# A change to a kernel

A Trainium2 kernel in raw Bass. Each change is traced through the code before it is run; then its result is given, and at the end why.

## The inputs

From the reference program:

~~~python
kernel_name = 'mk_gps_d2_gnn_r8_0c73e1'
~~~

The reference program's inputs, by name, type and shape:

~~~text
x: float32 [6250, 256]
src: int32 [200000]
dst: int32 [200000]
L0_gnn_W: float32 [256, 64]
L0_gnn_b: float32 [64]
L0_gnn_a_src: float32 [4, 64]
L0_gnn_a_dst: float32 [4, 64]
L0_mix_w_qkv: float32 [768, 256, 5]
L0_mix_bn_gamma: float32 [768]
L0_mix_bn_beta: float32 [768]
L0_mix_w_dw: float32 [768, 1, 5]
L0_mix_w_pw: float32 [768, 32, 1]
L0_mix_w_res: float32 [256, 512, 1]
L0_mix_b_res: float32 [256]
L0_ffn_Wg: float32 [256, 8]
L0_ffn_bg: float32 [8]
L0_ffn_bias: float32 [8]
L0_ffn_W1: float32 [8, 256, 512]
L0_ffn_b1: float32 [8, 512]
L0_ffn_W2: float32 [8, 512, 256]
L0_ffn_b2: float32 [8, 256]
L1_gnn_W: float32 [256, 256]
L1_gnn_attn_fc: float32 [4, 128]
L1_gnn_ln_gamma: float32 [256]
L1_gnn_ln_beta: float32 [256]
L1_gnn_ffn_w: float32 [256, 256]
L1_gnn_ffn_b: float32 [256]
L1_mix_Wqkv: float32 [256, 768]
L1_mix_Wproj: float32 [256, 256]
L1_mix_bproj: float32 [256]
L1_mix_ln_g: float32 [256]
L1_mix_ln_b: float32 [256]
L1_mix_Wg1: float32 [256, 64]
L1_mix_bg1: float32 [64]
L1_mix_Wg2: float32 [64, 256]
L1_mix_bg2: float32 [256]
L1_ffn_Wr: float32 [256, 8]
L1_ffn_br: float32 [8]
L1_ffn_W1: float32 [8, 256, 256]
L1_ffn_b1: float32 [8, 256]
L1_ffn_g1: float32 [8, 256]
L1_ffn_be1: float32 [8, 256]
L1_ffn_m1: float32 [8, 256]
L1_ffn_v1: float32 [8, 256]
L1_ffn_W2: float32 [8, 256, 256]
L1_ffn_b2: float32 [8, 256]
L1_ffn_g2: float32 [8, 256]
L1_ffn_be2: float32 [8, 256]
L1_ffn_m2: float32 [8, 256]
L1_ffn_v2: float32 [8, 256]
L1_ffn_Wo: float32 [8, 256, 256]
L1_ffn_bo: float32 [8, 256]
~~~

## The kernel

This version passes the check below. Parts that the changes do not touch are left out, as marked.

~~~python
import itertools
import math
import numpy as np
import concourse.bass as bass
from concourse import mybir
from contextlib import ExitStack, contextmanager
F32 = mybir.dt.float32
BF16 = mybir.dt.bfloat16
I32 = mybir.dt.int32
U32 = mybir.dt.uint32
ALU = mybir.AluOpType
ACT = mybir.ActivationFunctionType
AX = mybir.AxisListType
ds = bass.ds
P = 128
N = 6250
NT = -(-N // P)
LAST = N - (NT - 1) * P
# ... lines 19 to 21 left out
EJ = EC + 1
KT = 8
STEP_RING = 4
SPREAD_RING = 2
PAIR_STEPS = -(-EJ // KT)
# ... lines 27 to 36 stand in the diff
HALF2 = NTP // 2
AW = 260
BIG = 1.0e30
HEADROOM = 60.0
# ... lines 41 to 45 left out
class Chain:
# ... lines 47 to 57 left out
    def end(self):
        assert self.turn is None or self.n == self.per, (self.n, self.per)
# ... lines 60 to 83 left out
def stage_constants(nc, g, ctx):
    def sb(name, shape, dt=F32):
        return ctx.enter_context(nc.sbuf_tensor(name, shape, dt))
    g.iota_row = sb("iota_row", [P, P])
    g.lane = sb("lane", [P, 1])
    g.ident = sb("ident", [P, P])
    g.before = sb("before", [P, P])
# ... lines 91 to 94 left out
    with stage(nc) as own:
        made = own.enter_context(semaphore(nc, "iotas_made"))
        chain = own.enter_context(semaphore(nc, "const_chain"))
        with nc.Block() as block:
# ... lines 99 to 106 left out
            def _(dve):
                dve.wait_ge(made, 3)
                nc.vector.tensor_scalar(g.ident[:, :], g.iota_row[:, :], g.lane[:, :], None, ALU.is_equal)
                nc.vector.tensor_scalar(g.ident_h[:, :], g.iota_row[:, :], g.lane[:, :], None, ALU.is_equal)
                nc.vector.memset(g.never[:, :], -BIG)
                nc.vector.tensor_scalar(g.before[:, :], g.iota_row[:, :], g.lane[:, :], None, ALU.is_gt)
KEY_BASE = 0x40000000
COL_BITS = 13
# ... lines 115 to 120 stand in the diff
    M = 6
    PART = 10
    XS = 4
    SUMS, SQUARES, ROOT, LENGTH, LOG, FIRST, TILES_AT, LAST_SLOT = 0, 7, 14, 16, 18, 20, 22, 42
# ... lines 125 to 130 left out
    def enter(self, own):
# ... lines 132 to 144 left out
        self.ps_x = own.enter_context(nc.psum_tensor("ps_x0", [P, 512], F32))
        self.ps_r = own.enter_context(nc.psum_tensor("ps_r0", [P, 512], F32))
        self.ps_c = own.enter_context(nc.psum_tensor("ps_moment", [P, 2, 512], F32))
# ... lines 148 to 209 left out
    def scalar(self, act, s):
# ... lines 211 to 247 left out
        if self.TILES_AT <= s < self.LAST_SLOT:
            for i in self.tiles(s):
                if i + 1 < NTP:
                    norm(i + 1)
                if i < NTP:
                    act.wait_ge(self.turned, i + 1)
                    nc.scalar.copy(g.xt[:, :, i * P:(i + 1) * P], self.ps_x[:, 0:D].rearrange("p (c n) -> p c n", c=2)).then_inc(self.staged, 1)
# ... lines 255 to 257 left out
    def tensor(self, pe, s):
# ... lines 259 to 269 left out
        if self.TILES_AT <= s < self.LAST_SLOT:
            for i in self.tiles(s):
                if i < NTP:
# ... lines 273 to 275 left out
                    for c in range(2):
                        last = nc.tensor.transpose(self.ps_x[:, c * P:(c + 1) * P], self.xs[:, i % self.XS, c * P:(c + 1) * P], g.ident[:, :])
                    last.then_inc(self.turned, 1)
                if i >= 1:
# ... lines 280 to 288 left out
                    if t < NT:
                        rows = LAST if t == NT - 1 else P
# ... lines 291 to 293 left out
                        for c in range(2):
                            last = nc.tensor.matmul(self.ps_c[:, c, 0:D + 1], self.shifted[0:rows, t % 2, c * P:(c + 1) * P],
                                                    self.shifted[0:rows, t % 2, :], start=(t == 0), stop=(t == NT - 1))
                        last.then_inc(self.covered, 1)
    def vector(self, dve, s):
        nc, g = self.nc, self.g
        n, f, inv_f, q, lo, hi, small, scl, rstd = self.n, self.f, self.inv_f, self.q, self.lo, self.hi, self.small, self.scl, self.rstd
        if s == 2:
            dve.wait_ge(self.loaded, 80)
            nc.vector.tensor_copy(self.eye_a[:, 0:64], g.ident[0:64, 0:64]).then_inc(self.wide, 1)
# ... lines 304 to 347 left out
def stage_sort(nc, g, x, src, dst, guest):
# ... lines 349 to 366 left out
    with stage(nc) as own:
# ... lines 368 to 373 left out
        keys = [sb("keys_a", [P, SORTED]), sb("keys_b", [P, SORTED])]
        junk = sb("below_sign", [P, 2, 2 * PAIRS], BF16)
# ... lines 376 to 380 left out
        start_i = sb("start_i", [P, SINGLES], I32)
        odd_i = sb("odd_i", [P, SINGLES], I32)
        tile_of = sb("start_tile", [P, SINGLES])
        odd = sb("start_odd", [P, SINGLES])
        single_no = sb("single_no", [P, SINGLES])
        lane_of = sb("group_lane", [P, GROUPS])
        tile_hot = sb("tile_hot_s", [P, GROUPS, SINGLES])
        block_of = sb("block_of", [P, ENTRIES])
        end_col = sb("end_col", [NT, 1])
        own_pad = sb("own_pad_row", [P, 1])
        pair_no = sb("pair_no", [NT, PAIRS])
        past = junk[0:NT, 1, :].bitcast(F32)
        turned_keys = (dsts[:, 0:12 * P].bitcast(F32), junk[:, 0, 0:2 * P].bitcast(F32))
        ps = own.enter_context(nc.psum_tensor("ps_keys", [P, 4, 512], F32))
        rows_t = srcs[:, 0:GROUPS * P // 2].bitcast(BF16).rearrange("p (q n) -> p q n", n=P)
        list_turned, list_kept, list_out, listed = sem("list_turned"), sem("list_kept"), sem("list_out"), sem("listed")
        key_turned, key_kept, fetched, hot_made = sem("key_turned"), sem("key_kept"), sem("singles_fetched"), sem("start_hot_made")
        guest.enter(own)
        ps_a, ps_t, ps_b = guest.ps_r, guest.ps_x, guest.ps_c
# ... lines 400 to 406 left out
        at = [0, 0]
# ... lines 408 to 411 left out
        with nc.allow_non_contiguous_dma(reason="small columns"), nc.Block() as block:
            @block.sync
            def _(sp):
                sp.wait_ge(cleared, 2)
                sp.dma_start(srcs[:, 0:EC], src[0:EC * P].rearrange("(p j) -> p j", p=P)).then_inc(loaded, 16)
                sp.dma_start(dsts[:, 0:EC], dst[0:EC * P].rearrange("(p j) -> p j", p=P)).then_inc(loaded, 16)
                sp.dma_start(srcs[0:ER, EC:EJ], src[EC * P:E].rearrange("(p j) -> p j", j=1)).then_inc(loaded, 16)
# ... lines 419 to 430 stand in the diff
                nc.gpsimd.iota(edge_of[:, :], pattern=[[-P, NT]], base=1 - P, channel_multiplier=0,
                               allow_small_or_imprecise_dtypes=True).then_inc(iotas, 1)
                nc.gpsimd.iota(lane_i[:, :], pattern=[[0, 1]], base=0, channel_multiplier=1).then_inc(iotas, 1)
                nc.gpsimd.iota(single_no[:, :], pattern=[[1, SINGLES]], base=0, channel_multiplier=0,
# ... lines 435 to 437 left out
                nc.gpsimd.iota(pair_no[:, :], pattern=[[2 * P, PAIRS]], base=P - 1, channel_multiplier=0,
# ... lines 439 to 442 left out
            def _(act):
# ... lines 444 to 451 left out
                for n, (what, k, _) in enumerate(steps):
                    for h in range(2):
                        to = keys[now[h]]
                        for c, (g0, g1) in enumerate(CHUNKS[h]):
                            lo, hi = g0 * P, g1 * P
                            act.wait_ge(turned[h], 2 * n + c + 1)
                            of = ps[:, 2 * h + c, 0:hi - lo]
                            if what == "plain":
                                last = nc.scalar.copy(to[:, lo:hi], of)
                            elif k < 13:
                                v = to[:, lo:hi].rearrange("p (h f l) -> p h f l", f=4, l=1 << (k - 7))
                                u = of.rearrange("p (h f l) -> p h f l", f=4, l=1 << (k - 7))
                                nc.scalar.copy(v[:, :, 0:4:3, :], u[:, :, 0:4:3, :])
# ... lines 465 to 470 left out
                        now[h] = (now[h] + length + 1) % 2
                        guest.scalar(act, 2 * n + h)
                for c, (g0, g1) in enumerate(LISTS):
# ... lines 474 to 483 stand in the diff
                    pe.wait_ge(done[h], n + 1)
                    for c, (g0, g1) in enumerate(CHUNKS[h]):
                        for q in range(g0, g1):
                            last = nc.tensor.transpose(ps[:, 2 * h + c, (q - g0) * P:(q - g0 + 1) * P],
                                                       keys[of][:, q * P:(q + 1) * P], g.ident[:, :])
                        last.then_inc(turned[h], 1)
                now = [0, 0]
                for n, (what, k, _) in enumerate(steps):
                    for h in range(2):
# ... lines 493 to 498 left out
                        if n == 0 and h == 1:
                            pe.wait_ge(ends, 1)
                            nc.tensor.transpose(ps_t[0:NT, 0:P], cum[:, :], g.ident[:, :]).then_inc(ends_t, 1)
                        if n == 2 and h == 0:
                            pe.wait_ge(past_ready, 1)
                            for c in range(2):
                                last = nc.tensor.matmul(ps_b[:, c, 0:PAIRS // 2], g.ones[0:NT, :],
                                                        past[:, c * (PAIRS // 2):(c + 1) * (PAIRS // 2)], start=True, stop=True)
# ... lines 507 to 510 left out
                for h in range(2):
                    pe.wait_ge(done[h], len(steps) + 1)
                    for c in (2 * h, 2 * h + 1):
                        g0, g1 = LISTS[c]
                        for q in range(g0, g1):
                            last = nc.tensor.transpose(ps[:, c, (q - g0) * P:(q - g0 + 1) * P], keys[now[h]][:, q * P:(q + 1) * P], g.ident[:, :])
                        last.then_inc(key_turned, 1)
                    for c in (2 * h, 2 * h + 1):
                        pe.wait_ge(key_kept, c + 1)
                        for q in range(*LISTS[c]):
# ... lines 521 to 531 stand in the diff
                link = Chain(dve, chain)
                sgn = parity[:, 0:1]
                now = [0, 0]
                phase = [0, 0]
# ... lines 536 to 562 left out
                assert len(run_levels) % 2 == 0
                def run_level(h, i):
                    (lo, hi), (k, bit), (of, to) = SPANS[h], run_levels[i], (keys[i % 2], keys[1 - i % 2])
# ... lines 566 to 581 left out
                def merge(h, bits):
                    lo, hi = SPANS[h]
                    for bit in bits:
                        link(exchange(keys[now[h]], keys[1 - now[h]], lo, hi, bit))
# ... lines 586 to 592 left out
                def entry_blocks(s):
                    if s == 2:
                        dve.wait_ge(ends_t, 1)
                        link(nc.vector.tensor_copy(end_col[:, :], ps_t[0:NT, 0:1]))
# ... lines 597 to 603 stand in the diff
                def list_edges(lo, hi, key, part, down):
                    row, edge = part.bitcast(I32), key.bitcast(I32)
                    col, loc = g.col_idx[:, lo:hi], g.row_loc[:, lo:hi]
                    nc.vector.tensor_single_scalar(col, edge, (1 << COL_BITS) - 1, ALU.bitwise_and)
# ... lines 608 to 614 stand in the diff
                        link(nc.vector.tensor_tensor(two, two, down.unsqueeze(2).to_broadcast([P, (hi - lo) // 2, 2]), ALU.add))
                    link(nc.vector.scalar_tensor_tensor(part, loc, float(1 - P), loc, ALU.add, ALU.mult))
                    link(nc.vector.tensor_scalar(part, part, float(P), own_pad[:, 0:1], ALU.mult, ALU.min))
                    link(nc.vector.tensor_tensor(col, col, part, ALU.max))
# ... lines 619 to 621 left out
                def real_keys(lo, hi):
                    a, b = keys[0][:, lo:hi].bitcast(I32), keys[1][:, lo:hi].bitcast(I32)
                    link(nc.vector.tensor_scalar(a, srcs[:, lo:hi], COL_BITS, KEY_BASE, ALU.logical_shift_left, ALU.bitwise_or))
                    link(nc.vector.tensor_tensor(b, a, dsts[:, lo:hi], ALU.bitwise_or))
                def sign_keys(lo, hi):
                    link(nc.vector.tensor_scalar(keys[0][:, lo:hi], keys[1][:, lo:hi], sgn, None, ALU.mult))
# ... lines 628 to 636 left out
                link(nc.vector.memset(keys[1][:, EJ:SORTED].bitcast(I32), LAST_KEY))
# ... lines 638 to 640 left out
                link(nc.vector.tensor_scalar(cum[:, :], ps_a[:, 0:NT], -0.5, 0.5 * P * EJ, ALU.mult, ALU.add))
                dve.sem_inc(ends, 1)
                link(nc.vector.tensor_copy(start_i[:, :], cum[:, 0:SINGLES]))
                link(nc.vector.tensor_single_scalar(start_i[:, :], start_i[:, :], 7, ALU.logical_shift_right))
# ... lines 645 to 651 stand in the diff
                    if k == TOP:
                        ready(0)
                        ready(1)
                        of, to = keys[now[0]], keys[1 - now[0]]
# ... lines 656 to 668 left out
                        for h in range(2):
                            ready(h)
                            merge(h, reversed(range(7)))
# ... lines 672 to 683 stand in the diff
    ENDING = STEPS - (TURNS - 1) * STEP_RING
    VW = width - 4
    PARTS = 3
# ... lines 687 to 689 left out
    with stage(nc) as own:
# ... lines 691 to 694 left out
        got = sb("got", [P, STEP_RING, KT, width])
        st_idx = sb("st_idx", [P, STEP_RING, KT], I32)
        spread = sb("spread", [P, SPREAD_RING, KT * P], BF16)
        hot = sb("hot", [P, 2, KT, P])
        hot_t = sb("hot_t", [P, 2, KT, P], BF16)
        weighted = sb("weighted", [P, 2, KT, AW])
        z = sb("z", [P, KT, 4])
        z2 = sb("z2", [P, KT, 4])
        row_score = sb("row_score", [P, KT, SC])
# ... lines 704 to 708 left out
        weights = ps_w[:, 0:KT * 4].rearrange("p (k c) -> p k c", c=4)
        SP = PARTS * SC
        scores = ps_s[:, 0:KT * SP].rearrange("p (k a) -> p k a", a=SP)
        BEHIND = KT * SP
        count_to = ps_s[:, BEHIND:BEHIND + P]
        high, peak = (ps_s[:, BEHIND + P + k * KT * 4:BEHIND + P + (k + 1) * KT * 4].rearrange("p (k c) -> p k c", c=4) for k in range(2))
# ... lines 715 to 719 left out
        gathered = [sem(f"gathered{r}") for r in range(STEP_RING)]
        last_in = [sem(f"last_in{r}") for r in range(STEP_RING)]
        guest.enter(own)
        block = own.enter_context(nc.Block())
        def blocks_of(pair, count, engine):
            _, values = nc.values_load_multi_w_load_instructions(
                g.pair_block[0:1, ds(pair, count)], engines=(engine,), min_val=0, max_val=NT - 1,
                skip_runtime_bounds_check_because="stage_sort bounds every block number by NT - 1 before it is listed")
            return values
        def later(turn, r, by):
            return turn + (r + by) // STEP_RING, (r + by) % STEP_RING
        def exists(last, r, by):
            return not last or r + by < ENDING
# ... lines 733 to 743 stand in the diff
            return range(entries(i) // 2, entries(i))
        def all_turns(eng, one_turn):
            guest.phase = "first"
            one_turn(0, True, False)
            for lo, hi, guest.phase in guest.spans:
# ... lines 749 to 756 left out
        def _(pool):
            def gather(turn, r, first):
                j = turn * STEP_RING + r
                pool.wait_ge(idx_staged, j + 1)
                if not first:
                    pool.wait_ge(scaled, j - (STEP_RING - 1))
                if not first or r > 1:
                    t, q = (turn, r - 2) if r > 1 else (turn - 1, STEP_RING + r - 2)
                    pool.wait_ge(gathered[q], t * (16 * (KT - 1)) + 16 * (KT - 1))
                pool.nop(nofuse=True)
                for k in range(KT):
                    pool.indirect_dma_start(got[:, r, k, :], None, table,
                                            bass.IndirectOffsetOnAxis(ap=st_idx[:, r, k:k + 1], axis=0))\
                        .then_inc(gathered[r] if k < KT - 1 else last_in[r], 16)
            for r in range(STEP_RING):
                gather(0, r, True)
            assert (TURNS - 2) % AT_ONCE == 0
            with pool.Fori(0, (TURNS - 2) // AT_ONCE) as n:
                for k in range(AT_ONCE):
                    for r in range(STEP_RING):
# ... lines 777 to 780 left out
        def _(sp):
            def load(turn, r, first):
                i = turn * STEP_RING + r
                if not (first and r < SPREAD_RING):
                    sp.wait_ge(hot_t_ready, i - (SPREAD_RING - 1))
                sp.dma_start(spread[:, r % SPREAD_RING, :], row_list[ds(i, 1), :].to_broadcast([P, KT * P])).then_inc(spread_in[r % SPREAD_RING], 16)
# ... lines 787 to 792 left out
        def _(act):
            def stage_idx(turn, r):
                nc.scalar.copy(st_idx[:, r, :], g.col_idx[:, ds((turn * STEP_RING + r) * KT, KT)]).then_inc(idx_staged, 1)
            def weigh(turn, r, first):
                i = turn * STEP_RING + r
# ... lines 798 to 802 left out
            def one_turn(turn, first, last):
                for r in steps_of(last):
                    if not isinstance(turn, int) or (turn + 1) * STEP_RING + r < STEPS:
                        stage_idx(turn + 1, r)
                    if exists(last, r, 1):
                        t, q = later(turn, r, 1)
                        weigh(t, q, first and r + 1 < STEP_RING)
                    guest.scalar(act, turn, r)
            for r in range(STEP_RING):
# ... lines 812 to 815 left out
        def _(pe):
            def score(turn, r, first):
                i = turn * STEP_RING + r
# ... lines 819 to 822 left out
                for k in range(KT):
                    b = blocks[k * entries(i) // KT]
# ... lines 825 to 828 left out
            def sum_up(turn, r, first, half):
                i = turn * STEP_RING + r
# ... lines 831 to 833 left out
                for p in half:
                    if not (first and r == 0 and p < 2):
                        pe.wait_ge(added, first_entry(i) + (p - 1))
                    n = KT // entries(i)
# ... lines 838 to 841 left out
            def one_turn(turn, first, last):
                for r in steps_of(last):
                    sum_up(turn, r, first, low(turn * STEP_RING + r))
                    if exists(last, r, 2):
                        t, q = later(turn, r, 2)
                        score(t, q, first and r + 2 < STEP_RING)
                    guest.tensor(pe, turn, r)
                    sum_up(turn, r, first, high_of(turn * STEP_RING + r))
# ... lines 850 to 854 left out
        def _(dve):
            def one_hot(turn, r, first):
                i = turn * STEP_RING + r
                if not (first and r == 0):
                    dve.wait_ge(scored, i + 1)
                nc.vector.tensor_tensor(hot[:, r % 2, :, :], count_to.unsqueeze(1).to_broadcast([P, KT, P]),
                                        g.row_loc[:, ds(i * KT, KT)].unsqueeze(2).to_broadcast([P, KT, P]),
                                        ALU.is_equal).then_inc(hot_ready, 1)
            def one_hot_t(turn, r):
                i = turn * STEP_RING + r
                dve.wait_ge(spread_in[r % SPREAD_RING], (turn * (STEP_RING // SPREAD_RING) + r // SPREAD_RING) * 16 + 16)
                nc.vector.tensor_scalar(hot_t[:, r % 2, :, :].rearrange("p k n -> p (k n)"), spread[:, r % SPREAD_RING, :],
                                        g.lane[:, 0:1], None, ALU.is_equal).then_inc(hot_t_ready, 1)
            def exponents(turn, r):
                i = turn * STEP_RING + r
                link = Chain(dve, chain, 5 if TOPPED else 2, i)
                d = got[:, r, :, VW:width]
                dve.wait_ge(gathered[r], turn * (16 * (KT - 1)) + 16 * (KT - 1))
                dve.wait_ge(last_in[r], turn * 16 + 16)
                if isinstance(i, int) and i == 0:
# ... lines 875 to 888 left out
            def scale(turn, r):
                i = turn * STEP_RING + r
                dve.wait_ge(w_ready, i * 2 + 2)
                w = weights.unsqueeze(3).to_broadcast([P, KT, 4, 64])
                out = weighted[:, r % 2, :, 0:256].rearrange("p k (h d) -> p k h d", h=4)
                if shared:
                    v = got[:, r, :, 0:64].unsqueeze(2).to_broadcast([P, KT, 4, 64])
# ... lines 896 to 898 left out
            def add(turn, r, first, half, blocks):
                i = turn * STEP_RING + r
# ... lines 901 to 907 left out
            def one_turn(turn, first, last):
                for r in steps_of(last):
                    i = turn * STEP_RING + r
                    t, q = (turn, r - 1) if r else (turn - 1, STEP_RING - 1)
# ... lines 912 to 919 left out
                    if exists(last, r, 1):
                        one_hot(*later(turn, r, 1), first and r + 1 < STEP_RING)
# ... lines 922 to 969 left out
    _, passes = nc.values_load_multi_w_load_instructions(g.passes[0:1, 0:1], min_val=1, max_val=MOST_PASSES)
# ... lines 971 to 975 left out
def stage_l0_close(nc, g, of, table, mix):
# ... lines 977 to 979 left out
    with stage(nc) as own:
# ... lines 981 to 993 left out
        with nc.Block() as block:
# ... lines 995 to 1034 left out
            def _(dve):
# ... lines 1036 to 1052 left out
                rows = g.rows[:, :].rearrange("p (t c) -> p t c", c=8)
# ... lines 1054 to 1070 left out
class BallMix:
    TILES_ = NT
    spans = ((1, 2, "second"), (2, NT - 1, "tiles"), (NT - 1, NT, "tiles"), (NT, NT + 1, "drain"))
    M = 6
    CH = 3 * P
    def __init__(self, nc, g, mix):
        self.nc, self.g, self.mix = nc, g, mix
    def enter(self, own):
# ... lines 1079 to 1099 left out
        self.banks = own.enter_context(nc.psum_tensor("ps_mix", [P, 3, 512], F32))
# ... lines 1101 to 1171 left out
    def scalar(self, act, turn, r):
        nc, t = self.nc, turn
        def keep(j):
# ... lines 1175 to 1179 left out
            bank = self.banks[:, j % 3, 0:self.CH]
# ... lines 1181 to 1183 left out
            nc.scalar.copy(self.v[:, 4 * j:4 * j + 4, :], grp[:, :, 2, :]).then_inc(self.cat_kept, 1)
# ... lines 1185 to 1202 left out
        if r == 2 and self.has(t - 1):
# ... lines 1204 to 1211 left out
            nc.scalar.copy(self.ot[:, :], self.banks[:, 1, :]).then_inc(self.ot_ready, 1)
# ... lines 1213 to 1266 left out
WIDE_E = 512
# ... lines 1268 to 1275 left out
        self.of = w1, b1, w2, b2
# ... lines 1277 to 1281 left out
        to, of = ((self.w1s[:, e, 0:2 * WIDE_E].rearrange("p (c n) -> p c n", n=WIDE_E), w1[e].rearrange("(c p) n -> p c n", p=P)),
                  (self.w2s[:, e * 4:e * 4 + 4, :], w2[e].rearrange("(c p) n -> p c n", p=P)),
                  (self.w1s[:, e, 2 * WIDE_E:FIRST_E], b1[e].rearrange("(f p) -> p f", p=P)),
                  (self.b2s[:, e, :], b2[e:e + 1, :].to_broadcast([P, D])))[piece % 4]
        sp.dma_start(to, of).then_inc(self.weights_in, 16)
class TileOrder:
    def __init__(self, groups):
        ends = list(itertools.accumulate(groups))
        self.span = [(e - n, e) for n, e in zip(groups, ends)]
        self.of = [p for p, n in enumerate(groups) for _ in range(n)]
        at, self.second = -1, {}
        for j in range(len(self.of)):
            at = max(at + 1, self.span[self.of[j]][1] + 5)
# ... lines 1295 to 1318 left out
def stage_l0_out(nc, g, x, mix, acc, w, biases, comb, xn_rows):
# ... lines 1320 to 1323 left out
    with stage(nc) as own:
# ... lines 1325 to 1332 left out
        twice, apart, both, rstd, offset = (sb(name, [P, NT]) for name in ("mean_twice", "mean_apart", "squares", "rstd", "offset"))
# ... lines 1334 to 1343 left out
        with nc.Block() as block:
# ... lines 1345 to 1372 left out
            def _(act):
# ... lines 1374 to 1390 left out
                for i in range(NT + 1):
# ... lines 1392 to 1400 left out
                    if i >= 1:
# ... lines 1402 to 1405 left out
                        nc.scalar.copy(st[:, t % 2, :], ps_x[:, t % 2, 0:D]).then_inc(staged, 1)
# ... lines 1407 to 1488 left out
def stage_route(nc, g, comb, inputs):
    with stage(nc) as own:
# ... lines 1491 to 1498 left out
        at = sb("at8", [P, NTP])
# ... lines 1500 to 1521 left out
        ps_a = own.enter_context(nc.psum_tensor("ps_route_a", [P, 512], F32))
        ps_t = own.enter_context(nc.psum_tensor("ps_route_t", [P, 512], F32))
        ps_b = own.enter_context(nc.psum_tensor("ps_route_b", [P, 512], F32))
# ... lines 1525 to 1529 left out
        with nc.Block() as block:
# ... lines 1531 to 1546 left out
            def _(pe):
# ... lines 1548 to 1551 left out
                nc.tensor.transpose(ps_t[0:8, 0:P], end[:, :], g.ident[:, :]).then_inc(turned, 1)
                pe.wait_ge(past_made, 1)
                nc.tensor.matmul(ps_b[:, 0:SLOT_TILES], g.ones[0:8, :], past[:, :], start=True, stop=True).then_inc(tiles_of, 1)
# ... lines 1555 to 1633 left out
class TokenRows:
# ... lines 1635 to 1645 left out
    def load(self, sp, p):
# ... lines 1647 to 1650 left out
        for k in range(2):
            at = k * NPAD
            sp.dma_start(self.home(p, k)[:, 0:whole - a, :], self.y_rows[at + a * P:at + whole * P, :].rearrange("(t p) d -> p t d", p=P))\
                .then_inc(self.y_in[p % 2], 16)
            if b >= NT:
                sp.dma_start(self.home(p, k)[0:LAST, NT - 1 - a, :], self.y_rows[at + (NT - 1) * P:at + (NT - 1) * P + LAST, :]).then_inc(self.y_in[p % 2], 16)
# ... lines 1657 to 1677 left out
def stage_experts(nc, g, inputs, xn_rows, y_rows, after, tokens):
# ... lines 1679 to 1681 left out
    with stage(nc) as own:
# ... lines 1683 to 1718 left out
        with nc.Block() as block:
# ... lines 1720 to 1748 left out
            def _(pe):
# ... lines 1750 to 1757 left out
                def widen(turn, r, new, first):
# ... lines 1759 to 1763 left out
                    for f in range(4):
                        for c in range(2):
                            at = c * WIDE_E + f * P
# ... lines 1767 to 1783 left out
            def _(act):
                def keep_x(turn, r, new, first):
# ... lines 1786 to 1789 left out
                    nc.scalar.copy(xt[:, r % 2, :, :].rearrange("p c n -> p (c n)"), ps_x[:, r % 2, 0:D]).then_inc(x_kept, 1)
# ... lines 1791 to 1819 left out
class TableWeights:
    def __init__(self, nc, own, w, w_t, attn, gamma, beta, wg1, bg1, bias_row, row_of, spare):
        self.nc, self.of = nc, (w, w_t, attn, gamma, beta, wg1, bg1)
# ... lines 1823 to 1831 left out
        self.g1 = sb("g1raw", [P, 2, 64])
# ... lines 1833 to 1838 left out
    def load(self, sp):
        w, w_t, attn, gamma, beta, wg1, bg1 = self.of
        with self.nc.allow_non_contiguous_dma(reason="columns of weights"):
            sp.dma_start(self.wl[:, :, 0:D], w.rearrange("(c p) n -> p c n", p=P)).then_inc(self.loaded, 16)
            sp.dma_start(self.wt[:, :, :], w_t.rearrange("(c p) n -> p c n", p=P)).then_inc(self.loaded, 16)
            sp.dma_start(self.g1[:, :, :], wg1.rearrange("(c p) n -> p c n", p=P)).then_inc(self.loaded, 16)
# ... lines 1845 to 1853 left out
            for h in range(4):
                at = 64 * (h % 2)
                sp.dma_start(self.a[at:at + 64, h // 2, h:h + 1], attn[h:h + 1, 64:128].rearrange("o d -> d o")).then_inc(self.loaded, 16)
                sp.dma_start(self.a[at:at + 64, h // 2, 4 + h:5 + h], attn[h:h + 1, 0:64].rearrange("o d -> d o")).then_inc(self.loaded, 16)
GROUPS_E = (2, 5, 7, 7, 7, 7, 7, 5, 3)
def stage_l1_enter(nc, g, weights, tokens, table, hg, mix, w_qkv):
# ... lines 1860 to 1867 left out
    with stage(nc) as own:
# ... lines 1869 to 1877 left out
        twice, apart, both, sd, ratio = (sb(name, [P, NTP]) for name in ("mean_twice", "mean_apart", "squares", "sd", "ratio"))
# ... lines 1879 to 1899 left out
        with nc.allow_non_contiguous_dma(reason="columns of weights"), nc.Block() as block:
# ... lines 1901 to 1931 left out
            def _(act):
# ... lines 1933 to 1942 left out
                for i in range(NTP + 2):
# ... lines 1944 to 1953 left out
                    if 1 <= i <= NTP:
                        t = i - 1
                        act.wait_ge(turned, t + 1)
                        nc.scalar.copy(g.xt[:, :, t * P:(t + 1) * P], ps_x[:, t % 2, 0:D].rearrange("p (c n) -> p c n", c=2)).then_inc(staged, 1)
                    if i >= 2:
# ... lines 1959 to 1963 left out
                        nc.scalar.copy(row[:, t % ROWS, :], ps_r[:, t % 2, 0:W]).then_inc(row_ready, 1)
# ... lines 1965 to 1967 left out
            def _(pe):
# ... lines 1969 to 1976 left out
                for c in range(2):
                    last = nc.tensor.matmul(ps_r[:, 1, 0:64], bet_w[:, c, :], weights.g1[:, c, :], start=(c == 0), stop=(c == 1))
                last.then_inc(b_made, 1)
                for i in range(NTP + 6):
                    if i < NTP:
# ... lines 1982 to 1984 left out
                        for c in range(2):
                            last = nc.tensor.transpose(ps_x[:, i % 2, c * P:(c + 1) * P], xs[:, i % XS, c * P:(c + 1) * P], g.ident[:, :])
# ... lines 1987 to 2008 left out
                for m in range(2):
                    last = nc.tensor.matmul(ps_x[:, 0, m * P:(m + 1) * P], kwide[:, m, :], g.ident[:, :], start=True, stop=True)
                last.then_inc(k_spread, 1)
            @block.vector
            def _(dve):
# ... lines 2014 to 2039 left out
                for c in range(2):
                    nc.vector.tensor_copy(bet_w[:, c, :], weights.bet[:, c:c + 1].to_broadcast([P, P])).then_inc(wide, 1)
                    nc.vector.tensor_scalar(wl[:, c, 264:328], weights.g1[:, c, :], weights.gam[:, c:c + 1], None, ALU.mult)
# ... lines 2043 to 2086 left out
                rows = g.rows[:, :].rearrange("p (t c) -> p t c", c=8)
                link(nc.vector.tensor_copy(rows[:, :, 0:4], score[:, :, 4:8]))
# ... lines 2089 to 2091 left out
                link(nc.vector.tensor_tensor(rows[:, :, 4:8], rows[:, :, 0:4],
                                             allmax[:, 0:4].unsqueeze(1).to_broadcast([P, NTP, 4]), ALU.add))
                link(nc.vector.scalar_tensor_tensor(rows[:, :, 4:8], rows[:, :, 4:8], 0.2, rows[:, :, 4:8], ALU.mult, ALU.max))
                link(nc.vector.tensor_scalar(rows[:, :, 4:8], rows[:, :, 4:8], -HEADROOM, None, ALU.add))
# ... lines 2096 to 2099 left out
        self.nc, self.of, self.b = nc, (gamma, beta, w, w_r, b_r), b
# ... lines 2101 to 2107 left out
            sp.dma_start(self.bet[:, :], beta.rearrange("(c p) -> p c", p=P)).then_inc(landed, 16)
            sp.dma_start(self.wl8[:, :, :], w_r.rearrange("(c p) n -> p c n", p=P)).then_inc(landed, 16)
            sp.dma_start(self.bias8[:, :], b_r.rearrange("(o n) -> o n", o=1).to_broadcast([P, 8])).then_inc(landed, 16)
class GateMix:
# ... lines 2112 to 2118 stand in the diff
        self.nc, self.g, self.mix = nc, g, mix
    def enter(self, own):
        nc = self.nc
        def sb(name, shape, dt=F32):
# ... lines 2123 to 2136 left out
        self.banks = own.enter_context(nc.psum_tensor("ps_gate_mix", [P, 4, 512], F32))
# ... lines 2138 to 2149 left out
    def keys_tile(self, turn, r):
        if self.phase not in ("first", "keys", "last keys") or (self.phase == "last keys" and r >= 2):
            return None
        return turn * 2 + r // 2
    def out_tile(self, turn, r, behind=0):
        if self.phase not in ("first out", "out", "last"):
            return None
        j = (turn - self.OUT_AT) * 2 + r // 2 - behind
        if isinstance(j, int) and not 0 <= j < NT:
            return None
        return j
    def later_than(self, j, n):
        return not isinstance(j, int) or j >= n
    def load(self, sp, turn, r):
# ... lines 2164 to 2168 left out
        if self.phase == "first out" and r == 0 and turn == self.OUT_AT:
# ... lines 2170 to 2201 left out
    def tensor(self, pe, turn, r):
        nc, mix, bank, h = self.nc, self.mix, self.banks, r // 2
        i = self.keys_tile(turn, r)
        if i is not None and r % 2 == 0:
# ... lines 2206 to 2210 left out
            for c in range(2):
                nc.tensor.matmul(bank[:, 0, :], self.xin[:, h, c, :], mix.wkv[:, c, :], start=(c == 0), stop=False)
            nc.tensor.matmul(bank[:, 0, 0:D], self.g.ones[0:1, :], mix.small[0:1, :], start=False, stop=True).then_inc(self.kv_made, 1)
        if i is not None and r % 2 == 1:
            pe.wait_ge(self.kv_kept, i + 1)
            n = LAST if self.phase == "last keys" else P
            first = self.phase == "first" and r == 1
            for m in range(2):
                last = nc.tensor.matmul(bank[:, 1 + m, 0:P + 1], self.ke[0:n, m * P:(m + 1) * P], self.vv[0:n, m, :],
                                        start=first, stop=self.phase == "last keys")
            last.then_inc(self.used, 1)
        if self.phase == "last keys" and r == 2:
            pe.wait_ge(self.cx_ready, 2)
            for c in range(2):
                for m in range(2):
                    nc.tensor.matmul(bank[:, 0, c * D + m * P:c * D + (m + 1) * P], mix.wqt[:, m, c * P:(c + 1) * P], self.cx[:, m, :],
                                     start=True, stop=True).then_inc(self.wqc_made, 1)
        j, b = self.out_tile(turn, r), self.out_tile(turn, r, 1)
        if b is not None and r % 2 == 0:
            pe.wait_ge(self.og_ready, b + 1)
            pe.wait_ge(self.ht_ready, b + 1)
            for c in range(2):
                last = nc.tensor.transpose(bank[:, 2, P + c * P:P + (c + 1) * P], self.og[:, c, 0:P], self.g.ident[:, :])
            last.then_inc(self.og_turned, 1)
        if j is not None and r % 2 == 0:
# ... lines 2236 to 2238 left out
            nc.tensor.transpose(bank[:, 2, 0:P], self.hin[:, h, :], self.g.ident[:, :]).then_inc(self.ht_made, 1)
# ... lines 2240 to 2242 left out
            for c in range(2):
                last = nc.tensor.matmul(bank[:, 0, 0:D], self.xin[:, h, c, :], mix.wkv[:, c, 0:D], start=(c == 0), stop=(c == 1))
            last.then_inc(self.out_made, 1)
        if j is not None and r % 2 == 1:
# ... lines 2247 to 2251 left out
            nc.tensor.matmul(bank[:, 1, 0:D], self.ht[:, :], mix.small[:, :], start=True, stop=True).then_inc(self.gate_made, 1)
        if b is not None and r % 2 == 1:
# ... lines 2254 to 2256 left out
            for c in range(2):
                nc.tensor.matmul(bank[:, 3, 0:D], self.ogt[:, c, :], mix.wqt[:, c, :], start=(c == 0), stop=False)
            nc.tensor.matmul(bank[:, 3, 0:D], self.g.ones[0:1, :], mix.bias_row[:, :], start=False, stop=True).then_inc(self.proj, 1)
    def scalar(self, act, turn, r):
        nc, bank = self.nc, self.banks
        i = self.keys_tile(turn, r)
        if i is not None and r % 2 == 0:
# ... lines 2264 to 2268 left out
            nc.scalar.activation(self.ke[:, :], bank[:, 0, 0:D], ACT.Exp)
            nc.scalar.copy(self.vv[:, :, 0:P], bank[:, 0, D:2 * D].rearrange("p (m n) -> p m n", m=2)).then_inc(self.kv_kept, 1)
        j, b = self.out_tile(turn, r), self.out_tile(turn, r, 1)
        if j is not None and r % 2 == 0:
# ... lines 2273 to 2275 left out
            nc.scalar.copy(self.ht[0:64, :], bank[0:64, 2, 0:P]).then_inc(self.ht_ready, 1)
        if b is not None and r % 2 == 0:
# ... lines 2278 to 2280 left out
            nc.scalar.copy(self.ogt[:, :, :], bank[:, 2, P:3 * P].rearrange("p (c n) -> p c n", c=2)).then_inc(self.ogt_ready, 1)
        if j is not None and r % 2 == 1:
# ... lines 2283 to 2285 left out
            nc.scalar.activation(self.gate[:, :], bank[:, 1, 0:D], ACT.Sigmoid).then_inc(self.gate_ready, 1)
    def vector_first(self, dve, turn, r):
        nc, mix, bank = self.nc, self.mix, self.banks
        if self.phase == "last keys" and r == 2:
            dve.wait_ge(self.used, NT)
            nc.vector.reciprocal(self.rk[:, :], bank[:, 1:3, P]).then_inc(self.rk_ready, 1)
            dve.wait_ge(self.rk_ready, 1)
            for m in range(2):
                nc.vector.scalar_tensor_tensor(self.cx[:, m, :], bank[:, 1 + m, 0:P], self.rk[:, m:m + 1], mix.mask[:, :],
                                               ALU.mult, ALU.mult).then_inc(self.cx_ready, 1)
        if self.phase == "first out" and turn == self.OUT_AT and r == 0:
            dve.wait_ge(self.wqc_made, 4)
            nc.vector.tensor_copy(mix.wkv[:, :, 0:D], bank[:, 0, :].rearrange("p (c n) -> p c n", c=2)).then_inc(self.wqc_ready, 1)
# ... lines 2299 to 2307 left out
        if b is not None and r % 2 == 0:
            dve.wait_ge(self.proj, b + 1)
            if self.later_than(b, 2):
                dve.wait_ge(self.stored[r // 2], (turn - self.OUT_AT - 1) * 16)
# ... lines 2312 to 2316 left out
def stage_l1_tail(nc, g, acc, top, table, x_t, weights, comb, side):
# ... lines 2318 to 2320 left out
    with stage(nc) as own:
# ... lines 2322 to 2333 left out
        twice, apart, both = ([sb(f"{name}_{k}", [P, NT]) for k in range(2)] for name in ("mean_twice", "mean_apart", "squares"))
# ... lines 2335 to 2338 left out
        rows = g.rows[:, :].rearrange("p (t c) -> p t c", c=8)
# ... lines 2340 to 2350 left out
        with nc.allow_non_contiguous_dma(reason="columns of weights"), nc.Block() as block:
# ... lines 2352 to 2394 left out
            def _(act):
# ... lines 2396 to 2408 left out
                for i in range(order.ticks):
# ... lines 2410 to 2416 left out
                    if 1 <= i <= NT:
# ... lines 2418 to 2421 left out
                        nc.scalar.copy(st[:, t % 2, :, :].rearrange("p c n -> p (c n)"), ps_x[:, t % 2, 0:D]).then_inc(staged, 1)
# ... lines 2423 to 2425 left out
                    if i - 1 in order.second:
                        j = order.second[i - 1]
                        act.wait_ge(turned2, j + 1)
                        nc.scalar.copy(a3[:, j, 0:D], ps_x2[:, j % 2, 0:D]).then_inc(staged2, 1)
# ... lines 2430 to 2572 left out
def stage_ffn(nc, g, turned, comb, inputs, out):
    EPS = 0.001
    CUT = 4
    HALVES = ((0, CUT * P), (CUT * P, (SUP - CUT) * P))
    ws, par_in, bo, w_in, p_in, b_in = inputs.ws, inputs.par_in, inputs.bias, inputs.w_in, inputs.p_in, inputs.b_in
    with stage(nc) as own:
# ... lines 2579 to 2611 left out
        with nc.Block() as block:
# ... lines 2613 to 2626 left out
            def _(pe):
                def second_layer(q, par):
                    for f in range(2):
                        for hf in range(2):
                            j = f * 2 + hf
                            for c in range(2):
                                at, n = HALVES[hf]
# ... lines 2634 to 2717 left out
            def _(act):
# ... lines 2719 to 2727 left out
                def step(pair, par, s, first):
                    q = (pair * 2 + par) * SUPS + s
                    act.wait_ge(p_made, q * 7 + 1)
                    nc.scalar.copy(first_p[:, :], ps_h[:, 0, 0:half]).then_inc(p_kept, 1)
# ... lines 2732 to 2736 left out
                    for f in range(2):
                        for hf in range(2):
                            j = f * 2 + hf
                            act.wait_ge(h_made, q * 4 + (j + 1))
                            at, n = HALVES[hf]
                            relu(h2, 1, par, f, h2[:, f, at:at + n], ps_h[:, j, 0:n])
                def own_columns(pair, par):
                    e = pair * 2 + par
                    nc.scalar.copy(own_s[:, par, 0, :, :], scale[:, :, ds(e * 2, 2)]).then_inc(o_own, 1)
                    nc.scalar.copy(own_s[:, par, 1, :, :], shift[:, :, ds(e * 2, 2)]).then_inc(o_own, 1)
# ... lines 2747 to 2829 left out
def build_all(nc, A, out):
# ... lines 2831 to 2837 left out
    with ExitStack() as ctx:
# ... lines 2839 to 2841 left out
        g.rows = ctx.enter_context(nc.sbuf_tensor("rows", [P, NTP * 8], F32))
# ... lines 2843 to 2845 left out
        g.row_loc = ctx.enter_context(nc.sbuf_tensor("row_loc", [P, TILES], F32))
# ... lines 2847 to 2929 left out
~~~

## The check

Each version is built for the chip and then run in the instruction-level simulator with its race detector on. The run must end, and the outputs must be finite and agree with the reference within bounds. A version can fail by a data race, a semaphore race, a deadlock, NaN or inf, wrong values, a read of memory that it has not written, or a refusal by the build. The simulator fills memory that was never written with NaN and refuses most reads of bytes that still belong to an earlier tile.

## Change 1, to the kernel above

~~~diff
--- before.py
+++ after.py
@@ -27,10 +27,11 @@
 PAIRS = PAIR_STEPS * KT // 2
 SINGLES = NT - 1
 STEPS = PAIR_STEPS + SINGLES // KT
-ENTRIES = PAIRS + SINGLES
+ENTRIES = SINGLES + PAIRS
+SINGLE_STEPS = SINGLES // KT
 TILES = STEPS * KT
 SORTED = -(-EJ // P) * P
-assert SINGLES % KT == 0 and PAIR_STEPS % STEP_RING == 0
+assert SINGLES % KT == 0 and PAIR_STEPS % STEP_RING == 0 and SINGLE_STEPS <= 2 * STEP_RING
 D = 256
 NTP = NT + NT % 2
 NPAD = NTP * P
@@ -115,6 +116,7 @@
 LAST_KEY = KEY_BASE | ((64 * P - 1) << COL_BITS)
 GROUPS = SORTED // P
 LISTS = ((0, 4), (4, 8), (8, 12), (12, 13))
+ROW_LISTS = ((1, 4, 0), (4, 8, 1), (8, 12, 2), (12, 13, 3), (0, 1, 0))
 LOW_G = 8
 assert SORTED - P < TILES <= SORTED and N <= 64 * P and NPAD <= 1 << COL_BITS
 class BallTable:
@@ -419,12 +421,12 @@
                 sp.dma_start(dsts[0:ER, EC:EJ], dst[EC * P:E].rearrange("(p j) -> p j", j=1)).then_inc(loaded, 16)
                 guest.load(sp, x)
                 guest.spill(sp)
-                for c, (g0, g1) in enumerate(LISTS):
+                for c, (g0, g1, _) in enumerate(ROW_LISTS):
                     sp.wait_ge(list_kept, c + 1)
                     rows = min(P, TILES - g0 * P)
                     sp.dma_start(g.row_list.rearrange("i (k n) -> (i k) n", n=P)[g0 * P:min(g1 * P, TILES), :].rearrange("(q p) n -> p q n", p=rows),
                                  rows_t[0:rows, g0:g1, :]).then_inc(list_out, 16)
-                sp.wait_ge(list_out, 16 * len(LISTS))
+                sp.wait_ge(list_out, 16 * len(ROW_LISTS))
                 guest.arrived(sp)
             @block.gpsimd
             def _(pool):
@@ -474,10 +476,11 @@
                     act.wait_ge(key_turned, c + 1)
                     to = turned_keys[0][:, g0 * P:g1 * P] if g1 <= 12 else turned_keys[1]
                     nc.scalar.copy(to, ps[:, c, 0:(g1 - g0) * P]).then_inc(key_kept, 1)
-                for c, (g0, g1) in enumerate(LISTS):
+                for c, (g0, g1, bank) in enumerate(ROW_LISTS):
                     rows = min(P, TILES - g0 * P)
                     act.wait_ge(list_turned, c + 1)
-                    nc.scalar.copy(rows_t[0:rows, g0:g1, :], ps[0:rows, c, 0:(g1 - g0) * P].rearrange("p (q n) -> p q n", n=P)).then_inc(list_kept, 1)
+                    at = g0 % 4 * P
+                    nc.scalar.copy(rows_t[0:rows, g0:g1, :], ps[0:rows, bank, at:at + (g1 - g0) * P].rearrange("p (q n) -> p q n", n=P)).then_inc(list_kept, 1)
             @block.tensor
             def _(pe):
                 def turn(h, n, of):
@@ -521,11 +524,11 @@
                             of = turned_keys[0][:, q * P:(q + 1) * P] if q < 12 else turned_keys[1]
                             last = nc.tensor.matmul(ps_t[:, 0:SINGLES], of, tile_hot[:, q, :], start=(q == 0), stop=(q == GROUPS - 1))
                 last.then_inc(fetched, 1)
-                for c, (g0, g1) in enumerate(LISTS):
-                    pe.wait_ge(listed, 1 if g1 * P <= 2 * PAIRS else 2)
+                for g0, g1, bank in ROW_LISTS:
+                    pe.wait_ge(listed, 2 if g0 * P < SINGLES else 1)
                     for q in range(g0, g1):
                         n = min(P, TILES - q * P)
-                        last = nc.tensor.transpose(ps[0:n, c, (q - g0) * P:(q - g0 + 1) * P], g.row_loc[:, q * P:q * P + n], g.ident[:, :])
+                        last = nc.tensor.transpose(ps[0:n, bank, q % 4 * P:(q % 4 + 1) * P], g.row_loc[:, q * P:q * P + n], g.ident[:, :])
                     last.then_inc(list_turned, 1)
             @block.vector
             def _(dve):
@@ -597,7 +600,7 @@
                         nc.vector.tensor_scalar(past[:, :], pair_no[:, :], end_col[:, 0:1], None, ALU.is_ge).then_inc(past_ready, 1)
                     if s == 6:
                         dve.wait_ge(blocks_of, 1)
-                        link(nc.vector.tensor_scalar(block_of[:, 0:PAIRS].rearrange("p (c n) -> p c n", c=2), ps_b[:, :, 0:PAIRS // 2],
+                        link(nc.vector.tensor_scalar(block_of[:, SINGLES:ENTRIES].rearrange("p (c n) -> p c n", c=2), ps_b[:, :, 0:PAIRS // 2],
                                                      float(NT - 1), None, ALU.min))
                         link(nc.vector.tensor_copy(g.pair_block[:, :], block_of[0:1, :]))
                         link(nc.vector.tensor_scalar(block_of[:, :], block_of[:, :], float(-P), None, ALU.mult))
@@ -608,7 +611,7 @@
                     link(nc.vector.tensor_scalar(row, edge, COL_BITS, 64 * P - 1, ALU.logical_shift_right, ALU.bitwise_and))
                     link(nc.vector.tensor_copy(loc, row))
                     if down is None:
-                        down = block_of[:, PAIRS:ENTRIES]
+                        down = block_of[:, 0:SINGLES]
                         link(nc.vector.tensor_tensor(loc, loc, down, ALU.add))
                     else:
                         two = loc.rearrange("p (n two) -> p n two", two=2)
@@ -645,7 +648,7 @@
                 nc.vector.tensor_copy(tile_of[:, :], start_i[:, :])
                 link(nc.vector.tensor_single_scalar(odd_i[:, :], start_i[:, :], 1, ALU.bitwise_and))
                 link(nc.vector.tensor_copy(odd[:, :], odd_i[:, :]))
-                link(nc.vector.tensor_tensor(block_of[:, PAIRS:ENTRIES], single_no[:, :], odd[:, :], ALU.add))
+                link(nc.vector.tensor_tensor(block_of[:, 0:SINGLES], single_no[:, :], odd[:, :], ALU.add))
                 nc.vector.tensor_tensor(tile_hot[:, :, :], tile_of[:, :].unsqueeze(1).to_broadcast([P, GROUPS, SINGLES]),
                                         lane_of[:, :].unsqueeze(2).to_broadcast([P, GROUPS, SINGLES]), ALU.is_equal).then_inc(hot_made, 1)
                 for k in range(8, TOP + 1):
@@ -672,12 +675,12 @@
                 assert now[0] == now[1] and 2 * len(steps) == guest.LAST_SLOT
                 link(nc.vector.tensor_scalar(own_pad[:, :], g.lane[:, :], float(NT * P), None, ALU.add))
                 of, other = keys[now[0]], keys[1 - now[0]]
-                list_edges(0, 2 * PAIRS, of[:, 0:2 * PAIRS], other[:, 0:2 * PAIRS], block_of[:, 0:PAIRS])
+                list_edges(SINGLES, TILES, of[:, 0:2 * PAIRS], other[:, 0:2 * PAIRS], block_of[:, SINGLES:ENTRIES])
                 dve.sem_inc(listed, 1)
                 guest.moments(dve)
                 dve.wait_ge(fetched, 1)
                 link(nc.vector.tensor_copy(of[:, 2 * PAIRS:TILES], ps_t[:, 0:SINGLES]))
-                list_edges(2 * PAIRS, TILES, of[:, 2 * PAIRS:TILES], other[:, 2 * PAIRS:TILES], None)
+                list_edges(0, SINGLES, of[:, 2 * PAIRS:TILES], other[:, 2 * PAIRS:TILES], None)
                 dve.sem_inc(listed, 1)
 def stage_aggregate(nc, g, tag, table, width, shared, rows, row_list, acc, top, guest):
     TURNS = -(-STEPS // STEP_RING)
@@ -733,11 +736,11 @@
         def steps_of(last):
             return range(ENDING if last else STEP_RING)
         def entries(i):
-            return KT // 2 if not isinstance(i, int) or i < PAIR_STEPS else KT
+            return KT // 2 if not isinstance(i, int) or i >= SINGLE_STEPS else KT
         def first_entry(i):
-            if not isinstance(i, int) or i < PAIR_STEPS:
-                return i * (KT // 2)
-            return PAIRS + (i - PAIR_STEPS) * KT
+            if not isinstance(i, int) or i >= SINGLE_STEPS:
+                return i * (KT // 2) + SINGLE_STEPS * (KT // 2)
+            return i * KT
         def low(i):
             return range(entries(i) // 2)
         def high_of(i):
@@ -2112,7 +2115,7 @@
     KV_TURNS = NTP // 2
     OUT_AT = KV_TURNS
     END = 2 * KV_TURNS
-    spans = ((1, OUT_AT - 1, "keys"), (OUT_AT - 1, OUT_AT, "last keys"),
+    spans = ((1, 2, "keys"), (2, OUT_AT - 1, "keys"), (OUT_AT - 1, OUT_AT, "last keys"),
              (OUT_AT, OUT_AT + 1, "first out"), (OUT_AT + 1, OUT_AT + 2, "first out"), (OUT_AT + 2, END - 2, "out"),
              (END - 2, END - 1, "out"), (END - 1, END, "out"))
     def __init__(self, nc, g, mix):
~~~

### Trace

1. The hunks, in order.
- Constants: `ENTRIES` keeps its value; new `SINGLE_STEPS = SINGLES // KT`; new assert against `2 * STEP_RING`.
- New `ROW_LISTS`: five (g0, g1, bank) items, group 0 last, bank 0 of `ps` used twice.
- SP: five stores of `rows_t` into `g.row_list`; waits on `list_kept`, `list_out`.
- ScalarE: five copies from `ps` into `rows_t`, column offset `at`; `list_turned`, `list_kept`.
- TensorE: transposes of `g.row_loc` into `ps[.., bank, ..]`; new condition on `listed`.
- VectorE: `block_of` is reordered, singles at 0:SINGLES, pairs at SINGLES:ENTRIES (three hunks).
- VectorE: `list_edges` writes pairs to columns SINGLES:TILES and singles to 0:SINGLES of `g.col_idx`, `g.row_loc`.
- `entries` and `first_entry`: single steps come first.
- `GateMix.spans`: turn 1 becomes its own span.

2. Numbers. NT = 49, SINGLES = 48, SINGLE_STEPS = 6, and 6 <= 8 holds. `LISTS` ends at 13, so SORTED = 1664 and 1536 < TILES <= 1664. `BallMix.spans` ends at turn 50, followed by the last turn, so TURNS = 51 and STEPS lies in 201..204. PAIR_STEPS is a multiple of 4, so it is 196: STEPS = 202, TILES = 1616, PAIRS = 784, ENTRIES = 832, ENDING = 2. `GateMix.END` = 50 agrees.

3. Shapes in the sort. SINGLES:TILES is 1568 columns, equal to `2 * PAIRS`; `down` is 784 wide, equal to `(hi - lo) // 2`. The second call has 48 columns for `loc`, `key`, `part` and `block_of[:, 0:SINGLES]`. The singles part of `block_of` is written before the merge loop and the pairs part at s == 6, and only then is the whole copied to `g.pair_block` and scaled. All 832 columns are written before that read.

4. Aggregate indexing. Steps 0..5 have 8 entries each, at 0, 8, ..., 40. Step 6 gives 6·4 + 24 = 48, the first pair entry. Step 201 gives 828, covering 828..831, inside 832. Column 48 + 2n belongs to entry 48 + n, matching the new layout. A register-held i is treated as a pair step, so turns 0 and 1 must be static. `BallMix` has (1, 2, "second") and `GateMix` now has (1, 2, "keys"). A loop from turn 2 starts at i = 8, and a look back by one step gives i = 7 >= 6, a pair step. How `all_turns` runs a one-turn span is left out. The counts on `added` stay cumulative: `first_entry(i) + (p - 1)` is 47 for i = 6, p = 0.

5. TensorE list loop by hand. The condition `g0 * P < SINGLES` holds only for g0 = 0.
- Item 0: `listed` >= 1, q = 1..3, bank 0, columns 128..511, `list_turned` = 1.
- Item 1: q = 4..7, bank 1, `list_turned` = 2.
- Item 2: q = 8..11, bank 2, `list_turned` = 3.
- Item 3: q = 12, n = 80, bank 3, columns 0..127, `list_turned` = 4.
- Item 4: `listed` >= 2, q = 0, bank 0, columns 0..127, `list_turned` = 5.

Is `g.row_loc` written in time? Items 0..3 read columns 128..1615, inside 48:1616, written before the first `dve.sem_inc(listed, 1)`. Item 4 reads 0..127, and its wait for 2 follows both calls. While items 0..3 read, the second call writes only 0:48. No overlap arises there.

6. Earlier use of the banks. The key transposes in `ps[:, c, ...]` are copied out under `key_kept`, and TensorE passes `pe.wait_ge(key_kept, c + 1)` for c = 0..3 before the list loop. All four banks are free when item 0 starts.

7. ScalarE and SP by hand. For c = 0, `at` = 1 % 4 · 128 = 128, so it reads bank 0, columns 128..511, into `rows_t[:, 1:4]`. For c = 3, rows = 80, `at` = 0, bank 3. For c = 4, `at` = 0, bank 0, columns 0..127. The addresses match step 5. SP waits for `list_kept` >= c + 1, incremented by one engine in order, and finally for 80 on `list_out` from five DMAs. Every row of `g.row_list` from 0 to 1615 is stored once. No wait is unsatisfiable.

8. Bank 0 is now used twice. Is the transpose of item 4 ordered after the ScalarE read of c = 0? That read is `nc.scalar.copy(rows_t[0:rows, g0:g1, :], ps[0:rows, bank, at:at + ...]).then_inc(list_kept, 1)`, 128 partitions of bank 0. Its completion shows only on `list_kept`. The TensorE loop has one wait, `pe.wait_ge(listed, ...)`, and none on `list_kept`. In the passing version each item had its own bank c, so no such wait was needed.

9. Is there an indirect order through VectorE? The second increment of `listed` follows `guest.moments(dve)`, `dve.wait_ge(fetched, 1)` and the chained `list_edges`. `fetched` is incremented by the last `tile_hot` matmul, before any list transpose, so it says nothing of the c = 0 copy. The body of `guest.moments` is left out. The printed ScalarE code places its guest work, `guest.scalar(act, 2 * n + h)`, before the list copies, and the printed list copies increment only `list_kept`, on which the printed lines have only SP waiting. No printed line leads from the c = 0 copy to `listed` = 2.

10. Does it matter that the columns differ, 0..127 written against 128..511 read? The Trainium skill, page "PSUM — Partial Sum Buffer", states that a TensorE write and a ScalarE read on one bank and quadrant collide even at disjoint columns, and that the guard must be by bank and quadrant rather than by address. Both accesses cover all four quadrants of bank 0. ScalarE starts c = 0 once `list_turned` = 1; TensorE goes on through nine more transposes and issues item 4 as soon as `listed` = 2. In time the copy probably ends earlier, since VectorE has several chained instructions to run, but no semaphore makes it so. The two accesses are unordered on every schedule.

11. The remaining pairings. The c = 4 copy waits for `list_turned` >= 5, after the last write to bank 0. Copies c = 1..3 read banks that receive no later write. The VectorE read of `ps_t` concerns the guest's `ps_x`, a separate tensor. `rows_t` aliases `srcs`, read in `real_keys` long before `listed`. All new compute operands are PSUM or SBUF slices starting at partition 0, each transpose inside one bank. No allocation grows.

12. Weighing. The data layout, shapes and semaphore counts agree (steps 3 to 7), and the aggregate change is consistent as far as printed, with parts of `all_turns`, `sum_up` and `add` unseen. The one fault found is the TensorE write of group 0 into bank 0 of `ps`, unordered against the ScalarE read of groups 1..3 from the same bank. It lies in `stage_sort`, ahead of any aggregate stage, so it would be met first. The forecast is a PSUM bank conflict reported as a data race; a pass would need the check to judge by address only, or an order hidden in the omitted lines.

Verdict before the run: it fails with a data race (chance of passing: 30 in 100).

### Result

The version failed with a data race.

~~~text
PsumBankConflict: PSUM bank conflict (core 0): PE WRITE(ps_keys) and the earlier Activation READ(ps_keys) both use PSUM bank 0, partitions 0-31, and nothing orders them: the earlier instruction is Activation instruction #438 and engine PE is only synchronized with Activation instructions through #437.
Prior Instruction I-1194 : ACT TensorCopy wait:S[list_turned]>=1 out=[dt.bfloat16@srcs_set+128:[[3126, 128], [1, 384]]] in=[dt.float32@ps_keys_set+128:[[2048, 128], [1, 384]]]  update:S[list_kept]++1
Current Instruction I-2133 :  PE Matmult wait:S[listed]>=2 out=[dt.float32@ps_keys_set:[[2048, 128], [1, 128]]] in=[dt.float32@ident_set:[[128, 128], [1, 128]], dt.float32@row_loc_set:[[1616, 128], [1, 128]]] start_tensor_calc=True stop_tensor_calc=True is_transpose=True tile_size=(128, 128) tile_position=(0, 0)  update:S[list_turned]++1
~~~

## Trying a fix

Steps 8 to 10 found this. The earlier instruction, Activation #438, is the c = 0 copy that awaits `list_turned` >= 1; PE, synchronized only through #437, writes `ps_keys` bank 0 for group 0 after `listed` >= 2. The second use of bank 0 needs `list_kept` >= 1.

~~~diff
--- before.py
+++ after.py
@@ -527,4 +527,6 @@
                 for g0, g1, bank in ROW_LISTS:
                     pe.wait_ge(listed, 2 if g0 * P < SINGLES else 1)
+                    if g0 == 0:
+                        pe.wait_ge(list_kept, 1)
                     for q in range(g0, g1):
                         n = min(P, TILES - q * P)
~~~

The count 1 on `list_kept` comes from the c = 0 copy, so group 0 is written after bank 0 is read. That copy needs only `list_turned` >= 1, given three items earlier, so no cycle arises. Later increments come from ScalarE in order, after the counted one, so the wait is safe. Banks 1 to 3 are used once each. The remaining risk is a hidden fault in the aggregate stages, whose one-turn spans and entry loops are partly left out. Chance of passing: 80 in 100.

The patched version passed the check.

The run confirms the ordering fix and the counts in the simulator; the patched version was not run on a chip. The forecast's "given three items earlier" is off: item 0 gives `list_turned` = 1, four items before item 4. The patch cures the fault. It gives up only the overlap of group 0's transpose with the c = 0 copy, and keeps the whole change.

## Why change 1 failed

The rule that decides the case comes from the Trainium skill, page "PSUM — Partial Sum Buffer": a TensorE write and a ScalarE read must be kept apart per bank and quadrant, even at disjoint columns. Before the change each item of `LISTS` had its own bank `c`, and the waits on `key_kept` had freed all four, so TensorE needed no wait on `list_kept`.

A chip is exposed too (not run): by that page, an overlap raises `PSUM_COLLISION` and the reader mostly gets wrong data; only timing would separate the two here.

The trace in hindsight. The forecast of a data race was right, and steps 8 to 10 decided it. Step 2's TILES = 1616 is confirmed by the `row_loc` pitch, and step 10's nine transposes (4 + 4 + 1) recount. Step 9 rested on the left-out `guest.moments`; the message shows that it hides no order, and that the check does not judge by address alone. Step 4 rested on unseen parts of `all_turns`, `sum_up` and `add`; the patched version keeps that indexing and passes in the simulator. Step 10's remark that the copy probably ends earlier is a guess that no run timed.

To carry over. When a change makes two items of a list share one PSUM bank and quadrant, even at different columns, check that the later TensorE write is ordered after the earlier item's ScalarE or VectorE read, for example by a wait on the semaphore which that read increments or by a chain of waits through another engine.
